# Selective scan with experts, level-weighted attention and gated cell over sixteen items

A Trainium2 kernel in raw Bass, and a series of changes to it. Each change is traced through the code, then its result is given.

The kernel takes 16 items of 512 tokens through a selective scan with a top-1 expert layer, then a level-weighted attention, and carries a gated cell from item to item. Each engine runs its own stream of `stages(i, j)`, in which item j is in the scan half while the item before it, i, is in the attention half; the last stage has i = 15 and j = None. Matmuls write the PSUM banks `P0` and `P1`; the scalar and vector engines copy, exponentiate, normalise and sum out of them into SBUF tensors such as `vdw`, `x1T`, `lev` and `ob`. In the stages, order between engines, and read after write on one engine, comes from semaphore counts, nearly all of which grow by a fixed number per item, so a wait such as `i + 1` means item i's step is done. Buffers are reused from item to item, guarded by waits on the previous item's counts.

## The inputs

The reference program's inputs, by name, type and shape:

~~~text
L0_attn_x: float32 [16, 512, 128]
L0_attn_W_in: float32 [128, 512]
L0_attn_W_xp: float32 [256, 129]
L0_attn_W_B: float32 [64, 256]
L0_attn_W_C: float32 [64, 256]
L0_attn_W_out: float32 [256, 128]
L0_attn_D: float32 [256]
L0_attn_A_log: float32 []
L0_ffn_Wg: float32 [8, 128]
L0_ffn_ln_scale: float32 [8, 128]
L0_ffn_ln_bias: float32 [8, 128]
L0_ffn_W1: float32 [8, 128, 32]
L0_ffn_b1: float32 [8, 32]
L0_ffn_W2: float32 [8, 32, 128]
L0_ffn_b2: float32 [8, 128]
L1_attn_Wq: float32 [1024, 128]
L1_attn_Wk: float32 [1024, 128]
L1_attn_Wv: float32 [128, 128]
L1_attn_Wdl: float32 [192, 128]
L1_attn_Wdt: float32 [16, 128]
L1_attn_Wout: float32 [128, 128]
L1_attn_A_log: float32 [16]
L1_attn_dt_bias: float32 [16]
L1_attn_Lp: float32 [16, 12]
L1_attn_ln_g: float32 [128]
L1_attn_ln_b: float32 [128]
L1_ffn_wf: float32 [128, 128]
L1_ffn_uf: float32 [128, 128]
L1_ffn_bf: float32 [128]
L1_ffn_wi: float32 [128, 128]
L1_ffn_ui: float32 [128, 128]
L1_ffn_bi: float32 [128]
L1_ffn_wc: float32 [128, 128]
L1_ffn_uc: float32 [128, 128]
L1_ffn_bc: float32 [128]
L1_ffn_wo: float32 [128, 128]
L1_ffn_uo: float32 [128, 128]
L1_ffn_bo: float32 [128]
L1_ffn_in_c: float32 [128]
~~~

## The kernel

This version passes the check below. Parts that the changes do not touch are left out, as marked.

~~~python
import numpy as np
B, T, D = 16, 512, 128
TILES = T // 128
INNER, STATE = 256, 64
E, HID = 8, 32
H, HS, HD = 16, 64, 8
LEVELS = 10
CHUNK = 32
NODES = 32
EPS = 1e-5
BIG = 1e30
def _weight_columns():
    return {
        "Win": 2 * INNER, "wdelta": 2, "Dskip": 2, "A0": 1, "WgT": 32, "W1": E * HID,
        "lns": E, "lnb": E, "b1": 2, "Wout0": 2 * D, "W2": 2 * D, "b2": D,
        "Wvdw": 128 + 160 + 16 + 128, "dtb": H, "A1": H, "lng": D, "lnbias": D,
        "WoutT": D, "gates_x": 3 * D, "gates_c": 3 * D, "gate_b": 3, "uo": D, "bo": D, "c0": 1,
        "WinT": 2 * D, "WxpT": INNER, "WBC": INNER, "Lp": 160, "Wq": H * D, "Wk": H * D,
    }
def _const_columns():
    return {
        "ident": 128, "sel6": 128, "sel7": 128, "sel_last": 128, "left": 128, "right": NODES,
# ... lines 23 to 31 left out
def build(nc, x, weights, consts, out):
# ... lines 33 to 36 left out
    ACT, ALU, AX = mybir.ActivationFunctionType, mybir.AluOpType, mybir.AxisListType
    wat, wwidth = _offsets(_weight_columns())
    cat, cwidth = _offsets(_const_columns())
    with ExitStack() as ctx:
        def sb(name, cols, dt=fp32, rows=128):
            return ctx.enter_context(nc.sbuf_tensor(name, [rows, cols], dt))
        def psum(name):
            return ctx.enter_context(nc.psum_tensor(name, [128, 512], fp32))
        def sem(name):
            return ctx.enter_context(nc.semaphore(name))
        kept = wat["WinT"][0]
        W = sb("W", kept)
        K = sb("K", cwidth)
        def w(name, a=0, b=None, rows=128):
            at, width = wat[name]
            t = W if at < kept else gx
            at -= 0 if at < kept else kept
            return t[0:rows, at + a:at + (width if b is None else b)]
        def k(name, a=0, b=None, rows=128):
            at, width = cat[name]
            return K[0:rows, at + a:at + (width if b is None else b)]
        def tile(t, n, width=128):
            return t[:, n * width:(n + 1) * width]
        ident = k("ident")
        MB = sb("MB", INNER)
        MC = sb("MC", INNER)
        Mdelta = sb("Mdelta", 128)
        G = sb("G", H * 128)
        GT = sb("GT", H * 128)
# ... lines 66 to 101 left out
        VDW = 432
# ... lines 103 to 126 left out
        hx_dram = nc.dram_tensor("hx_scratch", (B, 128, T), fp32, kind="Internal").ap()
        res_dram = nc.dram_tensor("res_scratch", (B, 128, T), fp32, kind="Internal").ap()
        res = sb("res", T)
        WQ, WK = w("Wq"), w("Wk")
        FIRST = B // 2
# ... lines 132 to 151 left out
        R = {n: sem(n) for n in names}
        def later(i, n=0):
            return not (isinstance(i, int) and i == 0 and n == 0)
        def view(ap, spec, **sizes):
            return ap.rearrange(spec, **sizes)
        def spread(ap, shape):
            return ap.broadcast_to(shape)
        def head_bank(h):
            return P1[(2 + h) % 5] if h < 4 else P1[(3, 4, 0)[(h - 4) % 3]]
        block = ctx.enter_context(nc.Block())
        def schedule(eng, stages, before, after):
# ... lines 163 to 170 left out
        def _(sp):
# ... lines 172 to 175 left out
            def load_x(j):
                if later(j):
                    sp.wait_ge(R["x1_ready"], j)
                src = x[j:j + 1] if isinstance(j, int) else x[bass.ds(j, 1)]
                sp.dma_start(view(xin[:, :], "p (a k d) -> p a k d", a=1, d=D),
                             view(src, "a (k p) d -> p a k d", p=128)).then_inc(R["x_loaded"], 16)
            def row(dram, b):
                return view(dram[b:b + 1] if isinstance(b, int) else dram[bass.ds(b, 1)], "a p n -> p (a n)")
            def store_hx(i):
                sp.wait_ge(R["vdw_ready"], 4 * i + 4)
# ... lines 186 to 226 left out
        def _(pe):
            def before():
# ... lines 229 to 250 left out
                for g in range(4):
                    for n, (lhs, rhs) in enumerate(((WQ, WK), (WK, WQ))):
                        bank = (P1[3], P1[4])[n] if g % 2 == 0 else (P0[2], P0[1])[n]
                        if g >= 2:
                            pe.wait_ge(R["setup_ev"], 6 + 2 * (g - 2) + n + 1)
# ... lines 256 to 279 left out
            def logits(j):
                if not isinstance(j, int):
                    pe.wait_ge(R["tg_ready"], j - 1)
                elif j == 1:
                    pe.wait_ge(R["x1_ready"], 1)
                pe.wait_ge(R["xnT_ready"], j + 1)
                pe.matmul(P0[2][0:32, :], w("WgT"), xnT[:, :], start=True, stop=True).then_inc(R["logit_ps"], 1)
                pe.matmul(P0[0][:, :], Mdelta[:, :], xnT[:, :], start=True, stop=True).then_inc(R["delta_ps"], 1)
# ... lines 288 to 290 left out
            def scan_x(j):
                project(j, 1, "xhT_ready", j + 1, w("Win", 0, 128), "xi0_ps")
                project(j, 2, "top1_steps", 7 * j + 1, w("Win", 128, 256), "xi1_ps")
# ... lines 294 to 299 left out
            def gate_z(j, q):
                if q == 0:
                    project(j, 1, "bx1_ready", j + 1, w("Win", 256, 384), "z0_ps")
                else:
                    project(j, 2, "ch0_ready", j + 1, w("Win", 384, 512), "z1_ps")
            def gate_u(j, q):
                pe.wait_ge(R["top1_steps"], 7 * j + 7)
                if q == 0:
                    pe.wait_ge(R["ch1_ready"], j + 1)
                else:
                    pe.wait_ge(R["sz0_ready"], j + 1)
                pe.matmul(P0[q][:, :], expert_b[0:8, 128 * q:128 * q + 128], mask_b[0:8, :],
# ... lines 312 to 314 left out
            def out0(j):
                pe.wait_ge(R["sz1_ready"], j + 1)
                for name in ("y0_ready", "y1_ready", "g0_ready", "g1_ready"):
                    pe.wait_ge(R[name], j + 1)
                for n in range(TILES):
                    o, t = tile(P0[2], n), slice(128 * n, 128 * n + 128)
                    pe.matmul(o, y[:, t], w("Wout0", 0, D), start=True, stop=False)
                    pe.matmul(o, y[:, 128 * n + T:128 * n + T + 128], w("Wout0", D), start=False, stop=False)
                    pe.matmul(o, gelu[:, t], w("W2", 0, D), start=False, stop=False)
                    pe.matmul(o, gelu[:, 128 * n + T:128 * n + T + 128], w("W2", D), start=False, stop=False)
                    mm = pe.matmul(o, oh_b[0:24, t], b2_b[0:24, :], start=False, stop=True)
                mm.then_inc(R["out0_ps"], 1)
            def turn_x1(j):
                if later(j):
                    pe.wait_ge(R["lev_ready"], 4 * j)
                pe.wait_ge(R["xn1_ready"], j + 1)
                for n in range(TILES):
                    mm = pe.transpose(tile(P1[0], n), tile(xn1, n), ident)
                mm.then_inc(R["x1T_ps"], 1)
            def values(j):
                pe.wait_ge(R["x1T_ready"], j + 1)
                for n, free in enumerate(("dlam_ready", "ym_ready", "yt_ready", "x1T_ready")):
                    if n < 3 and later(j):
                        pe.wait_ge(R[free], 4 * j)
                    pe.matmul(P1[(2 + n) % 5][:, 0:VDW], tile(x1T, n), w("Wvdw"), start=True, stop=True)\
                        .then_inc(R["vdw_ps"], 1)
            def heads(i, a, b):
                for h in range(a, b):
                    if h < 4:
                        pe.wait_ge(R["vdw_ready"], 4 * i + h + 1)
                    else:
                        pe.wait_ge(R["gx_copied"], 16 * i + h - 2)
                    pe.matmul(head_bank(h)[:, :], tile(G, h), x1T[:, :], start=True, stop=True).then_inc(R["gx_ps"], 1)
# ... lines 348 to 355 left out
            def sums_to_tokens(i):
                pe.wait_ge(R["loaded"], 48)
                pe.wait_ge(R["cgC_ready"], i + 1)
                for n in range(TILES):
                    mm = pe.transpose(P1[2][:, 16 * n:16 * n + 16], cgC[:, 128 * n:128 * n + 128], k("ident", 0, 16, 16))
                mm.then_inc(R["cgT_ps"], 1)
            def left_ends(i):
                pe.wait_ge(R["cgt_ready"], i + 1)
                pe.matmul(P1[2][:, 64:128], k("sel6"), cgt[:, :], start=True, stop=True)
                pe.matmul(P1[2][:, 128:192], k("sel7"), cgt[:, :], start=True, stop=True)
                pe.matmul(P1[2][:, 192:224], k("sel_last"),
                          view(cgt[:, :], "p (a b h) -> p a b h", a=2, b=2)[:, :, 0, :], start=True, stop=True)
                pe.matmul(P1[2][:, 224:240], k("sel_last"), cgt[:, 16:32], start=True, stop=True)\
                    .then_inc(R["cgc_ps"], 1)
            def left_halves(i):
                pe.wait_ge(R["vp_ready"], i + 1)
                for n in range(TILES):
                    if n < 3:
                        pe.wait_ge(R["gx_copied"], 16 * i + 14 + n)
                    else:
                        pe.wait_ge(R["r_copied"], 4 * i + 1)
                    bank = P1[(3, 4, 0, 3)[n]]
# ... lines 378 to 380 left out
                    at = (0, 640, 1152, 1664)[n]
                    cols = 512 if n in (0, 2) else 384
                    pe.matmul(bank[:, 0:cols], tile(xn1, n), vp[:, at:at + cols], start=True, stop=True)\
                        .then_inc(R["r_ps"], 1)
# ... lines 385 to 396 left out
            def pair_scores(i, n):
                if n == 0:
                    pe.wait_ge(R["cgC_ready"], i + 1)
                    pe.wait_ge(R["gx_copied"], 16 * i + 16)
                else:
                    pe.wait_ge(R["w_ready"], 4 * i + n)
                for c in range(4):
# ... lines 404 to 407 left out
            def pair_levels(i, n):
                if n == 0:
                    pe.wait_ge(R["lev_diff"], i + 1)
                    pe.wait_ge(R["nodesT_ready"], i + 1)
                    pe.wait_ge(R["self_ready"], i + 1)
                else:
                    pe.wait_ge(R["dlam_ready"], 4 * i + n)
                pe.matmul(P1[2][:, :], k("left"), tile(nodesT, n, 512), start=True, stop=False)
# ... lines 416 to 439 left out
            def chunk_sums(i, n):
                if n > 0:
                    pe.wait_ge(R["yt_ready"], 4 * i + n)
                pe.wait_ge(R["ym_ready"], 4 * i + n + 1)
                for c in range(4):
                    mm = pe.matmul(P1[4][32 * c:32 * c + 32, 0:128], k("sum_heads"),
                                   view(tile(ym, n % 2, 512), "p (g c v) -> p g c v", g=4, c=4)[:, :, c, :],
                                   start=True, stop=True)
                mm.then_inc(R["y2_ps"], 1)
            def turn_out(i):
                pe.wait_ge(R["w_ready"], 4 * i + 4)
                pe.wait_ge(R["yt_ready"], 4 * i + 4)
                for n in range(TILES):
                    mm = pe.transpose(tile(P1[1], n), tile(yt, n), ident)
                mm.then_inc(R["ytT_ps"], 1)
            def project_out(i):
                pe.wait_ge(R["ytT_ready"], i + 1)
                for n in range(TILES):
                    mm = pe.matmul(tile(P1[1], n), tile(ytT, n), w("WoutT"), start=True, stop=True)
                mm.then_inc(R["wo_ps"], 1)
            def recurrence(i, j, n):
                if n == 0:
                    if later(i):
                        pe.wait_ge(R["c_ready"], i)
                free, done = ("g0_ready", "g1_ready", "x1_ready")[n], ("f_ps", "i_ps", "g_ps")[n]
                pe.wait_ge(R[free], B if j is None else j + 1)
                pe.matmul(P0[n][:, :], w("gates_x", 128 * n, 128 * n + 128), x1T[:, :], start=True, stop=False)
                pe.matmul(P0[n][:, :], w("gates_c", 128 * n, 128 * n + 128), cell[:, :],
                          start=False, stop=True).then_inc(R[done], 1)
            def stages(i, j):
                if j is None:
                    for n in range(3):
                        recurrence(i, j, n)
                if i is not None:
                    heads(i, 0, 4)
                if j is not None:
                    turn_x(j)
                if i is not None:
                    gates_to_rows(i)
                    heads(i, 4, 6)
                    sums_to_tokens(i)
                    heads(i, 6, 8)
                if j is not None:
                    logits(j)
                if i is not None:
                    left_ends(i)
                    heads(i, 8, 12)
                if j is not None:
                    scan_x(j)
                else:
                    cell_out()
                if i is not None:
                    heads(i, 12, 14)
                if j is not None:
                    scan_b(j)
                if i is not None:
                    heads(i, 14, H)
                if j is not None:
                    scan_c(j)
                if i is not None:
                    pair_scores(i, 0)
                    left_halves(i)
                    pair_levels(i, 0)
                    node_matrices(i)
                    pair_scores(i, 1)
                    levels(i, 0)
                    pair_levels(i, 1)
                    chunk_values(i, 0)
                if j is not None:
                    gate_z(j, 0)
                if i is not None:
                    levels(i, 1)
                    chunk_sums(i, 0)
                if j is not None:
                    gate_z(j, 1)
                if i is not None:
                    pair_scores(i, 2)
                    pair_levels(i, 2)
                    chunk_values(i, 1)
                if j is not None:
                    gate_u(j, 0)
                if i is not None:
                    chunk_sums(i, 1)
                    levels(i, 2)
                if j is not None:
                    gate_u(j, 1)
                if i is not None:
                    pair_scores(i, 3)
                    pair_levels(i, 3)
                    chunk_values(i, 2)
                    levels(i, 3)
                    chunk_sums(i, 2)
                    chunk_values(i, 3)
                if j is not None:
                    out0(j)
                    if i is not None:
                        for n in range(3):
                            recurrence(i, j, n)
                    turn_x1(j)
                if i is not None:
                    chunk_sums(i, 3)
                    turn_out(i)
                if j is not None:
                    values(j)
                if i is not None:
                    project_out(i)
            def cell_out():
                pe.wait_ge(R["c_ready"], B)
                pe.wait_ge(R["tf_ready"], B)
                for n in range(TILES):
                    mm = pe.matmul(tile(P0[0], n), tile(cell, n), w("uo"), start=True, stop=True)
                mm.then_inc(R["cp_ps"], 1)
            schedule(pe, stages, before, lambda: None)
        @block.scalar
        def _(act):
            def logs():
                act.preload_act_table_set("natural_log_exp_and_others")
            def gelus():
                act.preload_act_table_set("gelu_and_others")
            def before():
                logs()
                act.wait_ge(R["loaded"], 48)
                act.activation(neg_a0[:, :], w("A0"), ACT.Exp).then_inc(R["setup_ev"], 1)
                act.activation(neg_a1[:, :], w("A1"), ACT.Exp).then_inc(R["setup_done"], 1)
                act.wait_ge(R["setup_ps"], 1)
                for n in range(2):
                    cp = act.activation(tile(xi, n, 512), P0[n][:, :], ACT.Copy)
                cp.then_inc(R["setup_ev"], 1)
                act.wait_ge(R["setup_ps"], 3)
                act.activation(Mdelta[:, :], P1[1][:, 0:128], ACT.Copy).then_inc(R["setup_ev"], 1)
# ... lines 570 to 573 left out
                for g in range(4):
                    for n, dst in enumerate((G, GT)):
                        bank = (P1[3], P1[4])[n] if g % 2 == 0 else (P0[2], P0[1])[n]
                        act.wait_ge(R["setup_ps"], 5 + 2 * g + n)
                        act.activation(tile(dst, g, 512), bank[:, :], ACT.Copy, scale=HS ** -0.5)\
# ... lines 579 to 581 left out
            def rstd0(j):
                act.wait_ge(R["mv0_ready"], j + 1)
                act.activation(sm0[:, 0:4], view(mv0[:, :], "p (k s) -> p k s", s=2)[:, :, 1], ACT.Ln, bias=EPS)\
                    .then_inc(R["ln0_steps"], 1)
                act.wait_ge(R["ln0_steps"], 2 * j + 1)
                act.activation(sm0[:, 4:8], sm0[:, 0:4], ACT.Exp, scale=-0.5).then_inc(R["r0_ready"], 1)
                act.wait_ge(R["vr_steps"], 2 * j + 2)
                act.activation(sm0[:, 16:20], sm0[:, 12:16], ACT.Ln, bias=EPS).then_inc(R["ln0_steps"], 1)
                act.wait_ge(R["ln0_steps"], 2 * j + 2)
                act.activation(sm0[:, 20:24], sm0[:, 16:20], ACT.Exp, scale=-0.5).then_inc(R["q0_ready"], 1)
            def turned(j):
                if later(j):
                    act.wait_ge(R["z1_ps"], j)
                act.wait_ge(R["xnT_ps"], j + 1)
                act.activation(xnT[:, :], P0[0][:, :], ACT.Copy).then_inc(R["xnT_ready"], 1)
                if later(j):
                    act.wait_ge(R["u1_ps"], j)
                act.wait_ge(R["xhT_ps"], j + 1)
                act.activation(xhT[:, :], P0[1][:, :], ACT.Copy).then_inc(R["xhT_ready"], 1)
            def delta(j):
                act.wait_ge(R["delta_ps"], j + 1)
                if not isinstance(j, int):
                    act.wait_ge(R["fc_ready"], j - 1)
                act.activation(sp0[:, :], P0[0][:, :], ACT.Abs).then_inc(R["sp0_steps"], 1)
                act.wait_ge(R["sp0_steps"], 3 * j + 1)
                act.activation(sp0[:, :], sp0[:, :], ACT.Exp, scale=-1.0).then_inc(R["sp0_steps"], 1)
                act.wait_ge(R["sp0_steps"], 3 * j + 2)
                act.activation(sp0[:, :], sp0[:, :], ACT.Ln, bias=1.0).then_inc(R["sp0_steps"], 1)
# ... lines 610 to 616 left out
                    act.wait_ge(R[f"xi{q}_ps"], j + 1)
                    act.activation(tile(xi, q, T), P0[bank][:, :], ACT.Copy).then_inc(R[f"xi{q}_ready"], 1)
            def gates0(j):
                for q, bank in ((0, 1), (1, 2)):
                    if later(j):
                        act.wait_ge(R[f"y{q}_ready"], j)
                    act.wait_ge(R[f"z{q}_ps"], j + 1)
                    act.activation(tile(th, q, T), P0[bank][:, :], ACT.Tanh, scale=0.5).then_inc(R[f"th{q}_ready"], 1)
                if later(j):
                    act.wait_ge(R["out0_ps"], j)
                for q in range(2):
                    act.wait_ge(R[f"u{q}_ps"], j + 1)
                    act.activation(tile(gelu, q, T), P0[q][:, :], ACT.Gelu, bias=bias_u[:, q:q + 1])\
                        .then_inc(R[f"g{q}_ready"], 1)
            def rstd(i, mv, sm, ready, ln, done):
                act.wait_ge(R[ready], i + 1)
                act.activation(sm[:, 0:4], view(mv, "p (k s) -> p k s", s=2)[:, :, 1], ACT.Ln, bias=EPS)\
                    .then_inc(R[ln], 1)
                act.wait_ge(R[ln], i + 1)
                act.activation(sm[:, 4:8], sm[:, 0:4], ACT.Exp, scale=-0.5).then_inc(R[done], 1)
            def rstd2(i):
                rstd(i, mv2[:, :], sm2, "mv2_ready", "ln2_ready", "r2_ready")
            def turned1(i):
                if later(i):
                    act.wait_ge(R["g_ps"], i)
                    act.wait_ge(R["lev_ps"], 4 * i)
                act.wait_ge(R["x1T_ps"], i + 1)
                act.activation(x1T[:, :], P1[0][:, :], ACT.Copy).then_inc(R["x1T_ready"], 1)
            def values(i):
                if later(i):
                    act.wait_ge(R["vbd_ready"], 4 * i)
                if later(i):
                    act.wait_ge(R["vp_ready"], i)
                if later(i):
                    act.wait_ge(R["hx_stored"], 16 * i)
                for n in range(TILES):
                    act.wait_ge(R["vdw_ps"], 4 * i + n + 1)
                    act.activation(tile(vdw, n, VDW), P1[(2 + n) % 5][:, 0:VDW], ACT.Copy)\
                        .then_inc(R["vdw_ready"], 1)
            def heads(i, a, b):
                for h in range(a, b):
                    if h == 0:
                        if later(i):
                            act.wait_ge(R["s_ps"], 4 * i)
                    act.wait_ge(R["gx_ps"], 16 * i + h + 1)
                    act.activation(tile(gx, h, T), head_bank(h)[:, :], ACT.Copy).then_inc(R["gx_copied"], 1)
            def gate_logs(i):
                act.wait_ge(R["dt_in"], i + 1)
                act.activation(dts[:, 64:128], dts[:, 0:64], ACT.Abs).then_inc(R["dt_act"], 1)
                act.wait_ge(R["dt_act"], 3 * i + 1)
                act.activation(dts[:, 128:192], dts[:, 64:128], ACT.Exp, scale=-1.0).then_inc(R["dt_act"], 1)
                act.wait_ge(R["dt_act"], 3 * i + 2)
                act.activation(dts[:, 192:256], dts[:, 128:192], ACT.Ln, bias=1.0).then_inc(R["dt_act"], 1)
            def lam_logs(i):
                if later(i):
                    act.wait_ge(R["nodes_ready"], i)
                if later(i):
                    act.wait_ge(R["self_ready"], i)
                if later(i):
                    act.wait_ge(R["alpha_steps"], 2 * i)
                act.wait_ge(R["vdw_ready"], 4 * i + 4)
                act.activation(view(lam[:, :], "p (k c) -> p k c", k=TILES),
                               view(vdw[:, :], "p (k c) -> p k c", k=TILES)[:, :, 128:288], ACT.Abs)\
                    .then_inc(R["lam_steps"], 1)
                act.wait_ge(R["lam_steps"], 3 * i + 1)
                act.activation(lam[:, :], lam[:, :], ACT.Exp, scale=-1.0).then_inc(R["lam_steps"], 1)
                act.wait_ge(R["lam_steps"], 3 * i + 2)
                act.activation(lam[:, :], lam[:, :], ACT.Ln, bias=1.0).then_inc(R["lam_steps"], 1)
# ... lines 685 to 690 left out
            def left_halves(i):
                if later(i):
                    act.wait_ge(R["m_ps"], 4 * i)
                for n in range(TILES):
                    cols = 384 if n == 3 else 512
                    act.wait_ge(R["r_ps"], 4 * i + n + 1)
                    act.activation(rs[:, 512 * n:512 * n + cols], P1[(3, 4, 0, 3)[n]][:, 0:cols], ACT.Copy)\
                        .then_inc(R["r_copied"], 1)
            def node_matrices(i):
                if later(i):
                    act.wait_ge(R["lev_ps"], 4 * i)
                for g in range(4):
                    act.wait_ge(R["m_ps"], 4 * i + g + 1)
                    src = view(P1[(4, 0, 3, 4)[g]][:, 0:480], "p (a n e) -> p a n e", a=4, e=HD)
                    dst = view(ms[:, 0:1920], "p (n g a e) -> p g a n e", g=4, a=4, e=HD)[:, g]
                    for a in range(4):
                        cp = act.activation(dst[:, a], src[:, a], ACT.Copy)
                    cp.then_inc(R["m_copied"], 1)
            def project_out(i):
                act.wait_ge(R["ytT_ps"], i + 1)
                act.activation(ytT[:, :], P1[1][:, :], ACT.Copy).then_inc(R["ytT_ready"], 1)
            def recurrence(i, n):
                ps, done = (("f_ps", "tf_ready"), ("i_ps", "ti_ready"), ("g_ps", "tg_ready"))[n]
                act.wait_ge(R[ps], i + 1)
                act.activation((tf, ti, tg)[n][:, :], P0[n][:, :], ACT.Tanh, bias=w("gate_b", n, n + 1),
                               scale=(0.5, 0.5, 1.0)[n]).then_inc(R[done], 1)
            def end_tanh(b):
                act.wait_ge(R["end_sum"], b + 1)
                act.activation(end_hx[b], end_hx[b], ACT.Tanh).then_inc(R["end_tanh"], 1)
            def stages(i, j):
                if j is not None:
                    rstd0(j)
                if i is not None:
                    values(i)
                    if j is None:
                        gate_logs(i)
                    heads(i, 0, 2)
                    if j is not None:
                        gate_logs(i)
                    heads(i, 2, 4)
                if j is not None:
                    turned(j)
                if i is not None:
                    lam_logs(i)
                if j is None:
                    gelus()
                    for n in range(3):
                        recurrence(i, n)
                    logs()
                if i is not None:
                    heads(i, 4, 6)
                    if later(i):
                        rstd2(i - 1)
                    heads(i, 6, 8)
                if j is not None:
                    delta(j)
                if i is not None:
                    heads(i, 8, 10)
                    level_decay(i)
                    heads(i, 10, 12)
                if j is not None:
                    xi_copy(j)
                if i is not None:
                    heads(i, 12, 14)
                if j is not None:
                    decay(j)
                if i is not None:
                    heads(i, 14, H)
                    left_halves(i)
                    pair_decay(i)
                    node_matrices(i)
                gelus()
                if j is not None:
                    gates0(j)
                else:
                    for b in range(FIRST):
                        end_tanh(b)
                logs()
                if j is not None:
                    rstd(j, mv1[:, :], sm1, "mv1_ready", "ln1_ready", "r1_ready")
                    if i is not None:
                        gelus()
                        for n in range(3):
                            recurrence(i, n)
                    turned1(j)
                    if i is not None:
                        logs()
                if i is not None:
                    project_out(i)
            def after():
                rstd2(B - 1)
                gelus()
                for b in range(FIRST, B):
                    end_tanh(b)
            schedule(act, stages, before, after)
        @block.vector
        def _(dve):
            def before():
                dve.wait_ge(R["loaded"], 48)
                b2 = w("b2", rows=32)
                steps = [0]
                def step(ins):
                    steps[0] += 1
                    ins.then_inc(R["folded"], 1)
                    dve.wait_ge(R["folded"], steps[0])
                part, rest = am[:, 0:128], am[:, 128:256]
                step(dve.memset(am[:, 256:384], 0.0))
                for n in range(3):
                    step(dve.tensor_copy(b2_b[:, :], b2 if n == 0 else rest))
                    step(dve.tensor_copy(part, b2_b[:, :]))
                    step(dve.tensor_tensor(rest, b2 if n == 0 else rest, part, ALU.subtract))
                    step(dve.scalar_tensor_tensor(am[:, 256:384], part, k("b2_part", n, n + 1, 32), am[:, 256:384],
                                                  ALU.mult, ALU.add))
                step(dve.tensor_copy(b2_b[:, :], am[:, 256:384]))
                step(dve.tensor_copy(expert_b[:, :], k("expert", rows=32)))
                step(dve.memset(oh[:, :], 0.0))
                step(dve.memset(ones[:, :], 1.0))
                dve.wait_ge(R["setup_ps"], 2)
# ... lines 809 to 882 left out
            def delta(j):
                dve.wait_ge(R["sp0_steps"], 3 * j + 3)
                if later(j):
                    dve.wait_ge(R["h1_ready"], j)
                dve.scalar_tensor_tensor(decay0[:, :], P0[0][:, :], 0.0, sp0[:, :], ALU.max, ALU.add)\
                    .then_inc(R["delta_ready"], 1)
# ... lines 889 to 924 left out
            def norm1(i):
# ... lines 926 to 931 left out
                normalise(xn1, x1, mv1, sm1[:, 4:8]).then_inc(R["xn1_ready"], 1)
            def gates1(i):
                c = lambda n: dts[:, 64 * n:64 * n + 64]
                heads = lambda ap: view(ap, "p (k h) -> p k h", k=TILES)
                dve.wait_ge(R["vdw_ready"], 4 * i + 4)
                dve.tensor_tensor(heads(c(0)), view(vdw[:, :], "p (k c) -> p k c", k=TILES)[:, :, 288:304],
                                  spread(w("dtb").unsqueeze(1), [128, TILES, H]), ALU.add).then_inc(R["dt_in"], 1)
                dve.wait_ge(R["dt_act"], 3 * i + 2)
# ... lines 940 to 952 left out
                dve.wait_ge(R["dt_steps"], 6 * i + 6)
                dve.tensor_tensor(heads(c(9)), heads(c(8)), spread(neg_a1[:, :].unsqueeze(1), [128, TILES, H]), ALU.mult)\
                    .then_inc(R["g_ready"], 1)
            def lam_sum(i):
                dve.wait_ge(R["lam_steps"], 3 * i + 3)
                l = view(lam[:, :], "p (k c) -> p k c", k=TILES)
                dve.scalar_tensor_tensor(l, view(vdw[:, :], "p (k c) -> p k c", k=TILES)[:, :, 128:288], 0.0, l,
                                         ALU.max, ALU.add).then_inc(R["lam_ready"], 1)
            def node_lams(i):
                dve.wait_ge(R["lam_ready"], i + 1)
                if later(i):
                    dve.wait_ge(R["r_ps"], 4 * i)
                l = view(lam[:, :], "p (m l) -> p m l", l=LEVELS)
                nd = view(nodes[:, :], "p (m n) -> p m n", n=NODES)
                at = 0
                for level in range(5, 0, -1):
                    count = (CHUNK >> level) + (level == 1)
                    last = dve.tensor_tensor(nd[:, :, at:at + count], spread(l[:, :, level:level + 1], [128, 64, count]),
                                             spread(k("right", at, at + count).unsqueeze(1), [128, 64, count]), ALU.mult)
                    at += count
                last.then_inc(R["nodes_ready"], 1)
            def node_rows(i):
                dve.wait_ge(R["nodes_ready"], i + 1)
                if later(i):
                    dve.wait_ge(R["lam_ps"], 4 * i)
                dve.transpose(nodesT[:, :], nodes[:, :]).then_inc(R["nodesT_ready"], 1)
            def sums(i):
                dve.wait_ge(R["gT_ps"], i + 1)
                dve.tensor_tensor_scan(cgC[:, :], ones[:, :], P1[1][0:16, :], 0.0, ALU.mult, ALU.add)\
                    .then_inc(R["cgC_ready"], 1)
            def token_sums(i):
                dve.wait_ge(R["cgT_ps"], i + 1)
                if later(i):
                    dve.wait_ge(R["diff_ready"], i)
                dve.tensor_copy(cgt[:, :], P1[2][:, 0:64]).then_inc(R["cgt_ready"], 1)
            def level_factors(i):
                dve.wait_ge(R["cgc_ps"], i + 1)
                P = P1[2]
                dve.tensor_tensor(view(lev[:, 0:128], "p (a m) -> p a m", a=2), view(P[:, 64:192], "p (a m) -> p a m", a=2),
                                  spread(cgt[:, :].unsqueeze(1), [128, 2, 64]), ALU.subtract)
                dve.tensor_tensor(view(lev[:, 128:192], "p (a b h) -> p a b h", a=2, b=2),
                                  spread(view(P[:, 192:224], "p (a h) -> p a h", a=2).unsqueeze(2), [128, 2, 2, H]),
                                  view(cgt[:, :], "p (a b h) -> p a b h", a=2, b=2), ALU.subtract)
                dve.tensor_tensor(view(lev[:, 192:256], "p (a h) -> p a h", a=TILES),
                                  spread(P[:, 224:240].unsqueeze(1), [128, TILES, H]),
                                  view(cgt[:, :], "p (a h) -> p a h", a=TILES), ALU.subtract).then_inc(R["lev_diff"], 1)
                dve.wait_ge(R["lev_diff"], i + 1)
                dve.scalar_tensor_tensor(lev[:, :], lev[:, :], -1.0, lev[:, :], ALU.mult, ALU.min)\
                    .then_inc(R["lev_neg"], 1)
# ... lines 1002 to 1060 left out
            def tile_sum(i, n):
# ... lines 1062 to 1066 left out
                dve.tensor_tensor(tile(yt, n), lvs[:, :], P1[4][:, 0:128], ALU.add).then_inc(R["yt_ready"], 1)
            def attention_out(i):
                dve.wait_ge(R["wo_ps"], i + 1)
                if later(i):
                    dve.wait_ge(R["ng_ready"], i)
                dve.tensor_tensor(ob[:, :], P1[1][:, :], skip[:, :], ALU.add).then_inc(R["ob_ready"], 1)
            def norm2(i):
                dve.wait_ge(R["ob_ready"], i + 1)
                stats(ob, st2, mv2, "st2_ready", "mv2_ready", i)
                dve.wait_ge(R["r2_ready"], i + 1)
                normalise(ob, ob, mv2, sm2[:, 4:8]).then_inc(R["n_ready"], 1)
            def recurrence(i):
                dve.wait_ge(R["tf_ready"], i + 1)
                if later(i):
                    dve.wait_ge(R["c_ready"], i)
                dve.scalar_tensor_tensor(tf[:, :], tf[:, :], 1.0, cell[:, :], ALU.add, ALU.mult).then_inc(R["fc_ready"], 1)
                dve.wait_ge(R["tg_ready"], i + 1)
                dve.wait_ge(R["ti_ready"], i + 1)
                dve.scalar_tensor_tensor(ti[:, :], ti[:, :], 1.0, tg[:, :], ALU.add, ALU.mult).then_inc(R["ig_ready"], 1)
                dve.wait_ge(R["fc_ready"], i + 1)
                dve.wait_ge(R["ig_ready"], i + 1)
                dve.wait_ge(R["g_ps"], i + 1)
                dve.scalar_tensor_tensor(cell[:, :], tf[:, :], 0.5, ti[:, :], ALU.mult, ALU.add).then_inc(R["c_ready"], 1)
            def cell_out():
                dve.wait_ge(R["cp_ps"], 1)
                dve.wait_ge(R["res_init"], B)
                dve.tensor_tensor(view(c_out[:, :], "p (k d) -> p k d", d=D), view(P0[0][:, :], "p (k d) -> p k d", d=D),
                                  spread(w("bo").unsqueeze(1), [128, TILES, D]), ALU.add).then_inc(R["cp_ready"], 1)
            def end_add(b):
                dve.wait_ge(R["end_tanh"], b + 1)
                if b == B - 1:
                    dve.wait_ge(R["res_ready"], B)
                dve.tensor_tensor(end_hx[b], end_hx[b], end_res[b], ALU.add).then_inc(R["end_add"], 1)
            def stages(i, j):
                if j is not None:
                    norm0(j)
                else:
                    recurrence(i - 1)
                if i is not None:
                    if later(i):
                        attention_out(i - 1)
                    gates1(i)
                    if later(i) and j is not None:
                        recurrence(i - 1)
                    sums(i)
                    if later(i):
                        norm2(i - 1)
                    token_sums(i)
                    lam_sum(i)
                    level_factors(i)
                    node_lams(i)
                    node_rows(i)
                if j is not None:
                    delta(j)
                    turn_logits(j)
                if i is not None:
                    level_weights(i)
                if j is not None:
                    top1(j)
                    scan_inputs(j)
                else:
                    recurrence(i)
                    cell_out()
                if i is not None:
                    pair_exponents(i)
                if j is not None:
                    scans(j)
                if i is not None:
                    pair_weights(i, 0)
                    level_sum(i, 0)
                    pair_weights(i, 1)
                    own_heads(i, 0)
                if j is not None:
                    gate0(j, 0)
                if i is not None:
                    tile_sum(i, 0)
                    level_sum(i, 1)
                    pair_weights(i, 2)
                    own_heads(i, 1)
                if j is not None:
                    gate0(j, 1)
                if i is not None:
                    tile_sum(i, 1)
                    level_sum(i, 2)
                    pair_weights(i, 3)
                    own_heads(i, 2)
                    tile_sum(i, 2)
                    level_sum(i, 3)
                if j is None:
                    for b in range(FIRST):
                        end_add(b)
                else:
                    sum0(j)
                    norm1(j)
                if i is not None:
                    own_heads(i, 3)
                    tile_sum(i, 3)
            def after():
                attention_out(B - 1)
                norm2(B - 1)
                dve.wait_ge(R["end_loaded1"], 16 * (2 * (B - FIRST) - 1))
                for b in range(FIRST, B):
                    dve.tensor_tensor(end_hx[b], end_hx[b], c_out[:, :], ALU.add).then_inc(R["end_sum"], 1)
                    if b > FIRST:
                        end_add(b - 1)
                end_add(B - 1)
            schedule(dve, stages, before, after)
        @block.gpsimd
        def _(pool):
            def residual(j):
                pool.wait_ge(R["x1_ready"], j + 1)
                if later(j):
                    pool.wait_ge(R["res_stored"], 16 * j)
                pool.tensor_tensor(view(res[:, :], "p (k d) -> p k d", d=D), view(x1[:, :], "p (k d) -> p k d", d=D),
                                   spread(w("lnbias").unsqueeze(1), [128, TILES, D]), ALU.add).then_inc(R["res_init"], 1)
            def own_values(i):
                pool.wait_ge(R["vdw_ready"], 4 * i + 4)
                if later(i):
                    pool.wait_ge(R["y1_ps"], 4 * i)
                for n in range(TILES):
                    v = view(vdw[:, VDW * n:VDW * n + 128], "p (g v) -> p g v", g=4)
                    pool.tensor_tensor(view(tile(vbd, n, 512), "p (g c v) -> p g c v", g=4, c=4),
                                       spread(v.unsqueeze(2), [128, 4, 4, 32]),
                                       spread(k("own_chunk").unsqueeze(1).unsqueeze(3), [128, 4, 4, 32]), ALU.mult)\
                        .then_inc(R["vbd_ready"], 1)
            def own_level(i):
                pool.wait_ge(R["lam_ready"], i + 1)
# ... lines 1194 to 1294 left out
def kernel(**inputs):
# ... lines 1296 to 1329 left out
    args = [nc.dram_tensor(name, v.shape, fp32, kind="ExternalInput").ap() for name, v in arrays.items()]
    args.append(nc.dram_tensor("out_0", (B, T, D), fp32, kind="ExternalOutput").ap())
# ... lines 1332 to 1335 left out
~~~

## The check

Each version is built for the chip and then run in the instruction-level simulator with its race detector on. The run must end, and the outputs must be finite and agree with the reference within bounds. A version can fail by a data race (a PSUM bank conflict among them), a semaphore race, a deadlock, NaN or inf, wrong values, a read of memory that it has not written, or a refusal by the build. The simulator fills memory that was never written with NaN and refuses most reads of bytes that still belong to an earlier tile.

## Change 1, to the kernel above

~~~diff
--- before.py
+++ after.py
@@ -1103,18 +1103,16 @@
                 else:
                     recurrence(i - 1)
                 if i is not None:
+                    gates1(i)
                     if later(i):
-                        attention_out(i - 1)
-                    gates1(i)
-                    if later(i) and j is not None:
-                        recurrence(i - 1)
+                        if j is not None:
+                            recurrence(i - 1)
+                        norm2(i - 1)
+                    lam_sum(i)
                     sums(i)
-                    if later(i):
-                        norm2(i - 1)
+                    node_lams(i)
                     token_sums(i)
-                    lam_sum(i)
                     level_factors(i)
-                    node_lams(i)
                     node_rows(i)
                 if j is not None:
                     delta(j)
@@ -1161,8 +1159,8 @@
                 if i is not None:
                     own_heads(i, 3)
                     tile_sum(i, 3)
+                    attention_out(i)
             def after():
-                attention_out(B - 1)
                 norm2(B - 1)
                 dve.wait_ge(R["end_loaded1"], 16 * (2 * (B - FIRST) - 1))
                 for b in range(FIRST, B):
~~~

The change reorders the vector engine's stage, with `norm2(i - 1)`, `lam_sum` and `node_lams` earlier, and moves `attention_out(i)` to the end of its own stage. Two things are to be checked: whether `r2_ready` can reach `norm2(i - 1)` without work that waits for `sums(i)`, and whether `skip` and `P1[1]` hold item `i`'s values when `attention_out(i)` reads them.

On the scalar engine `rstd2(i - 1)` stands behind `lam_logs(i)` and `heads(i, 4, 6)`. The tensor engine issues `heads(i, 4, 6)` ahead of `sums_to_tokens(i)`, which waits for `cgC_ready`; heads 4 and 5 need `gx_copied` at 16i + 2 and 16i + 3, from `heads(i, 0, 4)`. `lam_logs(i)` needs `vdw_ready` 4i + 4 from `values(i)`. `mv2_ready` comes from `norm2(i - 1)` itself. So `r2_ready` reaches i without `sums(i)`. `lam_sum(i)` needs `lam_steps` 3i + 3, raised ahead of those heads.

`attention_out(i)` waits for `wo_ps` i + 1, on the last write of `project_out(i)` into `P1[1]`. `turn_out(i)` feeds it from `yt_ready` 4i + 4, raised by `tile_sum(i, 3)` just ahead; `values(j)`, between the two on the tensor engine, waits for `x1T_ready` j + 1, which rests on `norm1(j)`, also ahead. The vector queue is strict FIFO (Trainium skill, PSUM page), so this read precedes `gates1(i + 1)`, whose gates become the next rows in `P1[1]`.

For `skip`, `after()` already placed item 15's read directly behind `tile_sum(i, 3)`. Items 0 to 13 cross one call, the next `norm0(j)`, item 14 crosses `recurrence(14)` instead, and all carry the wait for `wo_ps` along; an earlier read admits no later item's `skip`.

Verdict: it passes the check.

Result: the version passed the check.

## Change 2, on top of change 1

~~~diff
--- before.py
+++ after.py
@@ -479,10 +479,10 @@
                     heads(i, 4, 6)
                     sums_to_tokens(i)
                     heads(i, 6, 8)
+                    left_ends(i)
                 if j is not None:
                     logits(j)
                 if i is not None:
-                    left_ends(i)
                     heads(i, 8, 12)
                 if j is not None:
                     scan_x(j)
@@ -533,11 +533,13 @@
                 if j is not None:
                     out0(j)
                     if i is not None:
-                        for n in range(3):
-                            recurrence(i, j, n)
+                        recurrence(i, j, 0)
+                        recurrence(i, j, 1)
                     turn_x1(j)
                 if i is not None:
                     chunk_sums(i, 3)
+                    if j is not None:
+                        recurrence(i, j, 2)
                     turn_out(i)
                 if j is not None:
                     values(j)
@@ -642,14 +644,14 @@
                     act.wait_ge(R["lev_ps"], 4 * i)
                 act.wait_ge(R["x1T_ps"], i + 1)
                 act.activation(x1T[:, :], P1[0][:, :], ACT.Copy).then_inc(R["x1T_ready"], 1)
-            def values(i):
-                if later(i):
+            def values(i, a, b):
+                if a == 0 and later(i):
                     act.wait_ge(R["vbd_ready"], 4 * i)
-                if later(i):
+                if a == 0 and later(i):
                     act.wait_ge(R["vp_ready"], i)
-                if later(i):
+                if a == 0 and later(i):
                     act.wait_ge(R["hx_stored"], 16 * i)
-                for n in range(TILES):
+                for n in range(a, b):
                     act.wait_ge(R["vdw_ps"], 4 * i + n + 1)
                     act.activation(tile(vdw, n, VDW), P1[(2 + n) % 5][:, 0:VDW], ACT.Copy)\
                         .then_inc(R["vdw_ready"], 1)
@@ -721,16 +723,14 @@
                 if j is not None:
                     rstd0(j)
                 if i is not None:
-                    values(i)
-                    if j is None:
-                        gate_logs(i)
                     heads(i, 0, 2)
-                    if j is not None:
-                        gate_logs(i)
+                    gate_logs(i)
                     heads(i, 2, 4)
                 if j is not None:
                     turned(j)
                 if i is not None:
+                    if later(i):
+                        rstd2(i - 1)
                     lam_logs(i)
                 if j is None:
                     gelus()
@@ -738,10 +738,7 @@
                         recurrence(i, n)
                     logs()
                 if i is not None:
-                    heads(i, 4, 6)
-                    if later(i):
-                        rstd2(i - 1)
-                    heads(i, 6, 8)
+                    heads(i, 4, 8)
                 if j is not None:
                     delta(j)
                 if i is not None:
@@ -770,13 +767,17 @@
                     rstd(j, mv1[:, :], sm1, "mv1_ready", "ln1_ready", "r1_ready")
                     if i is not None:
                         gelus()
-                        for n in range(3):
-                            recurrence(i, n)
+                        recurrence(i, 0)
+                        recurrence(i, 1)
                     turned1(j)
-                    if i is not None:
-                        logs()
                 if i is not None:
                     project_out(i)
+                    if j is not None:
+                        recurrence(i, 2)
+                if j is not None:
+                    values(j, 0, 1)
+                    logs()
+                    values(j, 1, TILES)
             def after():
                 rstd2(B - 1)
                 gelus()
@@ -1100,8 +1101,6 @@
             def stages(i, j):
                 if j is not None:
                     norm0(j)
-                else:
-                    recurrence(i - 1)
                 if i is not None:
                     gates1(i)
                     if later(i):
@@ -1123,6 +1122,7 @@
                     top1(j)
                     scan_inputs(j)
                 else:
+                    recurrence(i - 1)
                     recurrence(i)
                     cell_out()
                 if i is not None:
~~~

The change moves `left_ends`, the third `recurrence` gate, `values` and `rstd2` within the tensor and scalar streams, and puts the last stage's vector `recurrence(i - 1)` just before `recurrence(i)`. Two things are to be checked: whether `vdw` is free when `values(j, 0, 1)` overwrites it, and whether `c_ready` can reach the last stage's tensor `recurrence` without work queued behind that wait.

`values(j, 0, 1)`, near the end of the scalar stage, has j = i + 1 and waits for `vbd_ready` 4i + 4, `vp_ready` i + 1 and `hx_stored` 16i + 16. The vector read of `vdw` in `gates1(i)` precedes the `dt_in` that `gate_logs(i)` awaited. The read in `lam_sum(i)` ends before `node_lams(i)` passes `lam_ready`, ahead of `norm1(j)`, whose `xn1_ready` leads through `turn_x1(j)` to `turned1(j)`. So `vdw` is free.

In the last stage, i = 15, the tensor stream opens with `recurrence(15, None, 0)`, which waits for `c_ready` 15. The vector engine has run the recurrences of items 0 to 13, so the count is 14; item 14's call now stands behind `gates1(15)`. `gates1(15)` stops at `dve.wait_ge(R["dt_act"], 3 * i + 2)`, which is 47, with the count at 45.

`gate_logs(15)` would raise it, but the scalar stream has `heads(15, 0, 2)` in front, and head 0 waits for `gx_ps` 241 with the count at 240. The matmul that makes 241 is in `heads(15, 0, 4)`, behind the tensor engine's `c_ready` wait. The circle closes.

Verdict: it deadlocks.

Result: the version deadlocked.

~~~text
DeadlockException: Deadlock detected!
simulate(): machine quiescent with 17 timeline(s) still parked — deadlock:
  core 0 I-1626: parked on SemWait { wait: SyncWait { sync_type: semaphore, id: 187, ant_name: Some("gx_ps"), wait_mode: sem_ge_imm, wait_value: Some(241), wait_reg: None }, receive_overhead_ns: 8 }
  core 0 I-1628: parked on DeviceAcquire { device: Engine { engine: Activation, component: WAIT_STAGE }, role: OTHER, parts: DeviceParts { mask: 65535, mode: 0 } }
  core 0 I-1630: parked on DeviceAcquire { device: Engine { engine: Activation, component: WAIT_STAGE }, role: OTHER, parts: DeviceParts { mask: 65535, mode: 0 } }
  core 0 I-1632: parked on DeviceAcquire { device: Engine { engine: Activation, component: WAIT_STAGE }, role: OTHER, parts: DeviceParts { mask: 65535, mode: 0 } }
[cut]
~~~

## Change 3, on top of change 1

~~~diff
--- before.py
+++ after.py
@@ -479,10 +479,10 @@
                     heads(i, 4, 6)
                     sums_to_tokens(i)
                     heads(i, 6, 8)
+                    left_ends(i)
                 if j is not None:
                     logits(j)
                 if i is not None:
-                    left_ends(i)
                     heads(i, 8, 12)
                 if j is not None:
                     scan_x(j)
@@ -533,11 +533,13 @@
                 if j is not None:
                     out0(j)
                     if i is not None:
-                        for n in range(3):
-                            recurrence(i, j, n)
+                        recurrence(i, j, 0)
+                        recurrence(i, j, 1)
                     turn_x1(j)
                 if i is not None:
                     chunk_sums(i, 3)
+                    if j is not None:
+                        recurrence(i, j, 2)
                     turn_out(i)
                 if j is not None:
                     values(j)
@@ -642,14 +644,14 @@
                     act.wait_ge(R["lev_ps"], 4 * i)
                 act.wait_ge(R["x1T_ps"], i + 1)
                 act.activation(x1T[:, :], P1[0][:, :], ACT.Copy).then_inc(R["x1T_ready"], 1)
-            def values(i):
-                if later(i):
+            def values(i, a, b):
+                if a == 0 and later(i):
                     act.wait_ge(R["vbd_ready"], 4 * i)
-                if later(i):
+                if a == 0 and later(i):
                     act.wait_ge(R["vp_ready"], i)
-                if later(i):
+                if a == 0 and later(i):
                     act.wait_ge(R["hx_stored"], 16 * i)
-                for n in range(TILES):
+                for n in range(a, b):
                     act.wait_ge(R["vdw_ps"], 4 * i + n + 1)
                     act.activation(tile(vdw, n, VDW), P1[(2 + n) % 5][:, 0:VDW], ACT.Copy)\
                         .then_inc(R["vdw_ready"], 1)
@@ -721,16 +723,14 @@
                 if j is not None:
                     rstd0(j)
                 if i is not None:
-                    values(i)
-                    if j is None:
-                        gate_logs(i)
                     heads(i, 0, 2)
-                    if j is not None:
-                        gate_logs(i)
+                    gate_logs(i)
                     heads(i, 2, 4)
                 if j is not None:
                     turned(j)
                 if i is not None:
+                    if later(i):
+                        rstd2(i - 1)
                     lam_logs(i)
                 if j is None:
                     gelus()
@@ -770,13 +770,17 @@
                     rstd(j, mv1[:, :], sm1, "mv1_ready", "ln1_ready", "r1_ready")
                     if i is not None:
                         gelus()
-                        for n in range(3):
-                            recurrence(i, n)
+                        recurrence(i, 0)
+                        recurrence(i, 1)
                     turned1(j)
-                    if i is not None:
-                        logs()
                 if i is not None:
                     project_out(i)
+                    if j is not None:
+                        recurrence(i, 2)
+                if j is not None:
+                    values(j, 0, 1)
+                    logs()
+                    values(j, 1, TILES)
             def after():
                 rstd2(B - 1)
                 gelus()
~~~

The change moves `left_ends`, the third `recurrence` gate and `values` within the tensor and scalar streams, and adds `rstd2(i - 1)` before `lam_logs(i)`, keeping the call after `heads(i, 4, 6)`. Two things are to be checked: whether `vdw` is free when `values(j, 0, 1)` overwrites it, and whether `ln2_ready` and `r2_ready` counts match the waits that guard `sm2`.

`values(j, 0, 1)`, with j = i + 1, waits for `vbd_ready` 4i + 4, `vp_ready` i + 1 and `hx_stored` 16i + 16. The vector reads of `vdw` are over by then as well: `gates1(i)` through `dt_in`, and `lam_sum(i)` through `lam_ready`, `norm1(j)` and `turn_x1(j)` to the `x1T_ps` of `turned1(j)`. So `vdw` is free.

Each `rstd2(i - 1)` raises `ln2_ready` by 1 and its Exp waits for i. In stage 1 the first call takes the count to 1 and waits for 1. The second call's Ln writes `sm2[:, 0:4]` again and makes 2, yet its Exp still waits for 1, which the first call already supplied. The Exp is not held for the Ln before it. The VectorE page of the Trainium skill says the DRAIN after each op does not make a same-engine read after write safe, and here neither a covering wait nor an explicit drain stands between the two. This is a race on `sm2`.

Both Ln instructions take the same `mv2`, so a chip would read equal numbers here. There is also a second fault that does harm on a chip: `r2_ready` is 2 after stage 1, so `norm2(1)` in stage 2 passes its wait for 2 while `sm2[:, 4:8]` may hold item 0's values. It is met a stage later.

Verdict: it fails with a data race.

Result: the version failed with a data race.

~~~text
RaceCondition: Single-core race (core 0)
READ(sm2) without proper synchronization with prior op WRITE(sm2) which is Activation instruction #132, but this READ is only synchronized with Activation instructions through #128.
Prior Instruction I-1469 : ACT Activation wait:S[mv2_ready]>=R[Activation_Activation_schedule_fori_1381_i_snap_1384] out=[dt.float32@sm2_set:[[8, 128], [1, 4]]] in=[dt.float32@mv2_set+1:[[8, 128], [2, 4]], 0.00001, 1, 0] func=ActivationFunctionType.Ln  update:S[ln2_ready]++1
Current Instruction I-1471 : ACT Activation wait:S[ln2_ready]>=R[Activation_Activation_schedule_fori_1381_i_snap_1384] out=[dt.float32@sm2_set+4:[[8, 128], [1, 4]]] in=[dt.float32@sm2_set:[[8, 128], [1, 4]], 0, -0.5, 0] func=ActivationFunctionType.Exp  update:S[r2_ready]++1
~~~

## Change 4, on top of change 1

~~~diff
--- before.py
+++ after.py
@@ -479,10 +479,10 @@
                     heads(i, 4, 6)
                     sums_to_tokens(i)
                     heads(i, 6, 8)
+                    left_ends(i)
                 if j is not None:
                     logits(j)
                 if i is not None:
-                    left_ends(i)
                     heads(i, 8, 12)
                 if j is not None:
                     scan_x(j)
@@ -533,11 +533,13 @@
                 if j is not None:
                     out0(j)
                     if i is not None:
-                        for n in range(3):
-                            recurrence(i, j, n)
+                        recurrence(i, j, 0)
+                        recurrence(i, j, 1)
                     turn_x1(j)
                 if i is not None:
                     chunk_sums(i, 3)
+                    if j is not None:
+                        recurrence(i, j, 2)
                     turn_out(i)
                 if j is not None:
                     values(j)
@@ -642,14 +644,14 @@
                     act.wait_ge(R["lev_ps"], 4 * i)
                 act.wait_ge(R["x1T_ps"], i + 1)
                 act.activation(x1T[:, :], P1[0][:, :], ACT.Copy).then_inc(R["x1T_ready"], 1)
-            def values(i):
-                if later(i):
+            def values(i, a, b):
+                if a == 0 and later(i):
                     act.wait_ge(R["vbd_ready"], 4 * i)
-                if later(i):
+                if a == 0 and later(i):
                     act.wait_ge(R["vp_ready"], i)
-                if later(i):
+                if a == 0 and later(i):
                     act.wait_ge(R["hx_stored"], 16 * i)
-                for n in range(TILES):
+                for n in range(a, b):
                     act.wait_ge(R["vdw_ps"], 4 * i + n + 1)
                     act.activation(tile(vdw, n, VDW), P1[(2 + n) % 5][:, 0:VDW], ACT.Copy)\
                         .then_inc(R["vdw_ready"], 1)
@@ -721,16 +723,14 @@
                 if j is not None:
                     rstd0(j)
                 if i is not None:
-                    values(i)
-                    if j is None:
-                        gate_logs(i)
                     heads(i, 0, 2)
-                    if j is not None:
-                        gate_logs(i)
+                    gate_logs(i)
                     heads(i, 2, 4)
                 if j is not None:
                     turned(j)
                 if i is not None:
+                    if later(i):
+                        rstd2(i - 1)
                     lam_logs(i)
                 if j is None:
                     gelus()
@@ -738,10 +738,7 @@
                         recurrence(i, n)
                     logs()
                 if i is not None:
-                    heads(i, 4, 6)
-                    if later(i):
-                        rstd2(i - 1)
-                    heads(i, 6, 8)
+                    heads(i, 4, 8)
                 if j is not None:
                     delta(j)
                 if i is not None:
@@ -770,13 +767,17 @@
                     rstd(j, mv1[:, :], sm1, "mv1_ready", "ln1_ready", "r1_ready")
                     if i is not None:
                         gelus()
-                        for n in range(3):
-                            recurrence(i, n)
+                        recurrence(i, 0)
+                        recurrence(i, 1)
                     turned1(j)
-                    if i is not None:
-                        logs()
                 if i is not None:
                     project_out(i)
+                    if j is not None:
+                        recurrence(i, 2)
+                if j is not None:
+                    values(j, 0, 1)
+                    logs()
+                    values(j, 1, TILES)
             def after():
                 rstd2(B - 1)
                 gelus()
~~~

The change moves `left_ends`, the third `recurrence` gate and `values` within the tensor and scalar streams, and moves `rstd2(i - 1)` ahead of `lam_logs(i)`. Two things are to be checked: whether `mv2_ready` can reach `rstd2(i - 1)` without work the scalar engine has yet to issue, and whether `turned1(j)` overwrites `x1T` only after `recurrence(i, j, 2)` has read it.

`rstd2(i - 1)` waits for `mv2_ready` i, raised by the `stats` call in `norm2(i - 1)`. On the vector engine that call follows `norm0(j)`, `gates1(i)` and `recurrence(i - 1)`. The scalar `rstd0(j)` and `gate_logs(i)` stand ahead of `rstd2(i - 1)`, and `tf_ready`, `ti_ready` and `tg_ready` at i come from the previous stage, as does `ob_ready` i. `lam_sum(i)`, which needs `lam_logs(i)`, follows `norm2(i - 1)`. In the last stage `recurrence(14)` opens the vector stream and gives `c_ready` 15, so the tensor engine passes to `heads(15, 0, 4)` and the scalar engine reaches `gate_logs(15)`. The count arrives.

`turned1(j)` executes `act.wait_ge(R["g_ps"], j)`, which is i + 1, before its Copy into `x1T`. `recurrence(i, j, 2)` reads `x1T` in its first matmul and raises `g_ps` on its second; matmuls complete in program order, so i + 1 means the read is over. Ahead of it on the tensor engine, `turn_x1(j)` waits for `lev_ready` and `xn1_ready`, and `chunk_sums(i, 3)` for `yt_ready` and `ym_ready`. The wait for `x1T_ready` j + 1 is in `values(j)`, issued later, so no circle forms. `values(j, 0, 1)` keeps its three waits and follows `turned1(j)`, whose `x1T_ps` comes after the vector reads of `vdw` in `gates1(i)` and `lam_sum(i)`.

Verdict: it passes the check.

Result: the version passed the check.

## Change 5, on top of change 4

~~~diff
--- before.py
+++ after.py
@@ -1104,16 +1104,18 @@
                 else:
                     recurrence(i - 1)
                 if i is not None:
+                    if later(i):
+                        attention_out(i - 1)
                     gates1(i)
+                    if later(i) and j is not None:
+                        recurrence(i - 1)
+                    sums(i)
                     if later(i):
-                        if j is not None:
-                            recurrence(i - 1)
                         norm2(i - 1)
+                    token_sums(i)
                     lam_sum(i)
-                    sums(i)
+                    level_factors(i)
                     node_lams(i)
-                    token_sums(i)
-                    level_factors(i)
                     node_rows(i)
                 if j is not None:
                     delta(j)
@@ -1160,8 +1162,8 @@
                 if i is not None:
                     own_heads(i, 3)
                     tile_sum(i, 3)
-                    attention_out(i)
             def after():
+                attention_out(B - 1)
                 norm2(B - 1)
                 dve.wait_ge(R["end_loaded1"], 16 * (2 * (B - FIRST) - 1))
                 for b in range(FIRST, B):
~~~

The change restores the vector engine's earlier order, with `attention_out(i - 1)` ahead of `gates1(i)` and `norm2(i - 1)` after `sums(i)`, while the other engines keep their order. Two things are to be checked: whether `sums(i)` can finish while the scalar engine waits in `rstd2(i - 1)` for `mv2_ready`, and whether `P1[1]` keeps `project_out(i - 1)`'s result until `attention_out(i - 1)` reads it.

`sums(i)` waits for `gT_ps` i + 1 from `gates_to_rows(i)`, which the tensor engine issues behind `heads(i, 0, 4)` and `turn_x(j)`. Heads 0 to 3 wait for `vdw_ready`, at most 4i + 4, raised by `values(j, 0, 1)` and `values(j, 1, TILES)` of the previous stage. The gates come from `gates1(i)`, fed by `gate_logs(i)`, and the scalar engine issues `gate_logs(i)` and `turned(j)` ahead of `rstd2(i - 1)`. So `sums(i)` finishes while the scalar engine waits; `norm2(i - 1)` follows and raises `mv2_ready` to i. `token_sums(i)` and `lam_sum(i)` come after it, so `lam_logs(i)` may stand behind `rstd2(i - 1)`.

`project_out(i - 1)` writes `P1[1]` at the end of its stage. In the next stage `head_bank` sends heads 0 to 3 to `P1[2]`, `P1[3]`, `P1[4]` and `P1[0]`. The rows in `P1[1]` that `sums(i)` reads are made from the gates that `gates1(i)` completes with `g_ready`. On the vector engine's strict FIFO, `attention_out(i - 1)` precedes `gates1(i)`, so its read of `P1[1]`, released by `wo_ps` i, comes before those rows. For item 15, `after()` reads directly behind the last stage.

Verdict: it passes the check.

Result: the version passed the check.
